# A change to a kernel

A Trainium2 kernel in raw Bass. Each change is traced through the code before it is run; then its result is given, and at the end why.

## The inputs

From the reference program:

~~~python
kernel_name = 'mk_flamingo_gated_d2_seqx_r4_9d2ee8'
~~~

The reference program's inputs, by name, type and shape:

~~~text
x: float32 [4, 512, 256]
ctx_1024: float32 [4, 512, 256]
g_xattn: float32 [2]
g_ffn: float32 [2]
L0_xattn_Wq: float32 [256, 256]
L0_xattn_bq: float32 [256]
L0_xattn_Wk: float32 [256, 256]
L0_xattn_bk: float32 [256]
L0_xattn_Wv: float32 [256, 256]
L0_xattn_bv: float32 [256]
L0_xattn_rel_emb: float32 [16, 249]
L0_ffn_W1: float32 [256, 1024]
L0_ffn_b1: float32 [1024]
L0_ffn_quantum_phases: float32 [1024]
L0_ffn_quantum_weights_real: float32 [1024]
L0_ffn_quantum_weights_imag: float32 [1024]
L0_ffn_W2: float32 [1024, 256]
L0_ffn_b2: float32 [256]
L1_xattn_Wq: float32 [256, 256]
L1_xattn_bq: float32 [256]
L1_xattn_Wk: float32 [256, 256]
L1_xattn_bk: float32 [256]
L1_xattn_Wv: float32 [256, 256]
L1_xattn_bv: float32 [256]
L1_xattn_Wo: float32 [256, 256]
L1_xattn_bo: float32 [256]
L1_ffn_ln_gamma: float32 [256]
L1_ffn_ln_beta: float32 [256]
L1_ffn_mu: float32 [256, 16, 16]
L1_ffn_scale: float32 [1]
L1_ffn_w1: float32 [16, 256, 64]
L1_ffn_b1: float32 [16, 64]
L1_ffn_w2: float32 [16, 64, 256]
L1_ffn_b2: float32 [16, 256]
~~~

## The kernel

This version passes the check below. Parts that the changes do not touch are left out, as marked.

~~~python
from contextlib import ExitStack
import concourse.bass as bass
from concourse import mybir
F32 = mybir.dt.float32
F32R = mybir.dt.float32r
BF16 = mybir.dt.bfloat16
FP16 = mybir.dt.float16
ALU = mybir.AluOpType
ACT = mybir.ActivationFunctionType
AX = mybir.AxisListType
P = 128
B, S, D = 4, 512, 256
H = 16
DH = D // H
TOK = B * S
NT = TOK // P
QT = S // P
KC = D // P
F = 1024
FT = F // P
E_, SL, HID = 16, 16, 64
ES = E_ * SL
# ... lines 23 to 60 left out
            def _(pool):
                for sem in self.sems:
                    pool.sem_clear(sem)
# ... lines 64 to 66 left out
    def sb(self, name, shape, dt=F32):
        return self.ctx.enter_context(self.nc.sbuf_tensor(name, shape, dt))
# ... lines 69 to 80 left out
    chain, sin_in, sin_out, tanh_done = s("ld_chain"), s("ld_sinin"), s("ld_sinout"), s("ld_tanh")
# ... lines 82 to 84 left out
        def sb(name, shape, dt=F32):
            return local.enter_context(nc.sbuf_tensor(name, shape, dt))
# ... lines 87 to 89 left out
        turned = [local.enter_context(nc.psum_tensor(f"turned{i}", [P, 512], F32)) for i in range(4)]
# ... lines 91 to 150 left out
            def _(pool):
                pool.memset(k.ident[:, :], 0.0).then_inc(zeroed, 1)
                pool.memset(antif[:, :], 0.0).then_inc(zeroed, 1)
                pool.memset(k.ones[:, :], 1.0).then_inc(zeroed, 1)
                pool.wait_ge(zeroed, 3)
                pool.affine_select(out=k.ident[:, :], in_=k.ident[:, :], compare_op=ALU.not_equal, fill=1.0,
                                   base=0, pattern=[[-1, P]], channel_multiplier=1).then_inc(diag, 1)
                pool.affine_select(out=antif[:, :], in_=antif[:, :], compare_op=ALU.not_equal, fill=1.0,
                                   base=1 - P, pattern=[[1, P]], channel_multiplier=1).then_inc(diag, 1)
                pool.wait_ge(diag, 2)
                pool.tensor_scalar(k.anti[:, :], antif[:, :], 1.0, 0.0, ALU.mult, ALU.add).then_inc(ident_done, 1)
                pool.tensor_scalar(k.identb[:, :], k.ident[:, :], 1.0, 0.0, ALU.mult, ALU.add).then_inc(ident_done, 1)
                pool.wait_ge(ident_done, 2)
            @block.tensor
            def _(pe):
                pe.wait_ge(diag, 2)
                pe.wait_ge(loaded, LOADS)
                for n in range(4):
                    for ic in range(KC):
                        for oc in range(KC):
                            last = pe.transpose(turned[n][:, ic * D + oc * P:ic * D + oc * P + P],
                                                wraw[:, n, oc, ic * P:ic * P + P], k.ident[:, :])
                    last.then_inc(wt_ready, 1)
# ... lines 174 to 176 left out
                def then(ins):
                    step[0] += 1
                    ins.then_inc(chain, 1)
                    dve.wait_ge(chain, step[0])
# ... lines 181 to 222 left out
    stats, aggr, eps_done, sd_done, rstd_done, normed, turned, taken = map(
        s, ("stats", "aggr", "eps", "sd", "rstd", "normed", "turned", "taken"))
    AHEAD_BANKS = 2 * KC
    with ExitStack() as local:
        def sb(n, shape, dt=F32):
            return local.enter_context(nc.sbuf_tensor(f"{name}_{n}", shape, dt))
        st = sb("st", [P, NT, 6])
# ... lines 230 to 233 left out
        xn = sb("xn", [P, 2, QT, D])
# ... lines 235 to 263 left out
            def _(act):
                act.sem_inc(taken, AHEAD_BANKS)
                if norm:
                    act.wait_ge(eps_done, 1)
                    act.activation(sd[:, :], var[:, :], ACT.Sqrt).then_inc(sd_done, 1)
                with act.Fori(0, B // 2) as i:
                    for e in range(2):
                        for c in range(KC):
                            act.wait_ge(turned, i * 2 * KC + e * KC + c + 1 + AHEAD_BANKS)
                            act.activation(dst[:, c, bass.ds(i * 2 * S + e * S, S)], bank[e][c][:, :],
                                           ACT.Copy).then_inc(taken, 1)
            @block.tensor
            def _(pe):
                pe.sem_inc(turned, AHEAD_BANKS)
                with pe.Fori(0, B // 2) as i:
                    for e in range(2):
                        pe.wait_ge(normed, i * 2 * QT + e * QT + QT)
                        pe.wait_ge(taken, i * 2 * KC + e * KC + KC)
                        for c in range(KC):
                            for j in range(QT):
                                last = pe.transpose(bank[e][c][:, j * P:j * P + P],
                                                    xn[:, e, j, c * P:c * P + P], k.ident[:, :])
                            last.then_inc(turned, 1)
def project_phase(k, layer):
# ... lines 288 to 290 left out
    stored = [s(f"stored{u}") for u in range(2 * KC)]
# ... lines 292 to 294 left out
    scale = (DH ** -0.5, 1.0)
    moving = (k.hT, k.ctxT)
    RING = 2 * KC
    with ExitStack() as local:
        def sb(n, shape, dt=F32):
            return local.enter_context(nc.sbuf_tensor(f"pr{layer}_{n}", shape, dt))
# ... lines 301 to 305 left out
        bank = [local.enter_context(nc.psum_tensor(f"pr{layer}_bank{i}", [P, S], F32)) for i in range(RING)]
        vbank = [local.enter_context(nc.psum_tensor(f"pr{layer}_vbank{i}", [P, D], F32)) for i in range(2)]
# ... lines 308 to 374 left out
            def _(sp):
                for u in range(RING):
                    sp.sem_inc(stored[u], 16)
                with sp.Fori(0, B) as b:
                    for u, (w, c) in enumerate(units):
                        sp.wait_ge(low_done, b * RING + u + 1 + RING)
                        sp.dma_start(k.parts[w].ap()[:, c * P:c * P + P, bass.ds(b * S, S)].rearrange("n p t -> p n t"),
                                     part[:, u, :, :]).then_inc(stored[u], 16)
                for u in range(RING):
                    sp.wait_ge(stored[u], 16 * (B + 1))
def attention_phase(k, layer):
# ... lines 386 to 395 left out
    max_made, max_taken, scores_made, exp_done = map(s, ("maxmade", "maxtaken", "scores", "exp"))
# ... lines 397 to 399 left out
    ones_done = s("ones")
# ... lines 401 to 404 left out
    with ExitStack() as local:
        def sb(n, shape, dt=F32):
            return local.enter_context(nc.sbuf_tensor(f"at{layer}_{n}", shape, dt))
# ... lines 408 to 411 left out
        mx = sb("mx", [P, 2, NT])
# ... lines 413 to 439 left out
        with nc.Block() as block:
# ... lines 441 to 471 left out
            def _(pe):
                pe.sem_inc(pv_done, RING)
                def maxima(i, d, j):
                    buf, b = d // B % STACKS, d % B
                    if b == 0 and j == 0:
                        pe.wait_ge(stack_in[buf], i * (LOADS * 16) + (d // BODY + 1) * LOADS * 16)
                    g, m = divmod(j, MG)
                    if m == 0:
                        pe.wait_ge(max_taken, i * (BODY * MGU) + d * MGU + g + 1)
                    mm = pe.matmul(mbank[g % 2][:, m, :], qs[0:KROWS, buf, b * S + j * P:b * S + j * P + P],
                                   ks[0:KROWS, buf, b * S:b * S + S], start=True, stop=True)
                    if m == MG - 1:
                        mm.then_inc(max_made, 1)
# ... lines 485 to 500 left out
                def values(i, d, kt):
# ... lines 502 to 511 left out
                    for qt in range(QT):
                        pe.matmul(obank[buf][:, qt * 64:qt * 64 + VW], hi(buf, kt, qt), k.v[:, b * QT + kt, h, :],
                                  start=kt == 0 and qt == 0, stop=False, skip_group_check=True)
                        mm = pe.matmul(obank[buf][:, qt * 64:qt * 64 + VLO], remn[:, buf, kt, qt * P:qt * P + P],
                                       k.v[:, b * QT + kt, h, 0:VLO], start=False, stop=kt == QT - 1,
                                       skip_group_check=True)
# ... lines 518 to 528 left out
                def slot(i, c, now, ahead):
# ... lines 530 to 542 left out
            def _(act):
                act.sem_inc(exp_done, 2)
                act.sem_inc(out_taken, 2)
                def exp(i, d, kt):
# ... lines 547 to 561 left out
                def slot(i, c, now, ahead):
# ... lines 563 to 571 left out
            def _(dve):
                dve.sem_inc(max_taken, 2)
                def maxima(i, d, g):
                    dve.wait_ge(max_made, i * (BODY * MGU) + d * MGU + g + 1)
                    buf, t = d // B % 2, d % B * QT + g * MG
                    if biased:
                        dve.memset(tick[:, g:g + 1], 0.0)
                        for m in range(MG):
                            end = (g * MG + m) * P + S
                            last = slab[:, d // B % STACKS, end - 1:end]
                            back = bass.AP(slab, last.offset, [list(last.ap[0]), [-1, S]])
# ... lines 583 to 589 left out
                def negate(a, i, c, buf):
# ... lines 591 to 608 left out
                def slot(i, c, now, ahead):
# ... lines 610 to 619 left out
            def _(pool):
# ... lines 621 to 631 left out
                def remainders(i, d):
                    for kt in range(QT):
                        if not on_dve(d, kt):
                            pool.wait_ge(exp_done, i * (BODY * QT) + d * QT + kt + 1 + 2)
# ... lines 636 to 640 left out
                def slot(i, c, now, ahead):
# ... lines 642 to 649 left out
def combine(k, dve, chain_sem, start, t, out, gate):
    parts = k.oraw[:, t, :, 1:VW].rearrange("p h (n d) -> p h d n", n=3)
    dve.tensor_reduce(k.osum[:, t % 2, :, :], parts, AX.X, ALU.add).then_inc(chain_sem, 1)
    dve.reciprocal(k.orec[:, t % 2, :], k.oraw[:, t, :, 0]).then_inc(chain_sem, 1)
    dve.wait_ge(chain_sem, start + 2)
    rec = k.orec[:, t % 2, :].unsqueeze(2).to_broadcast([P, H, DH])
# ... lines 656 to 658 left out
def residual0_phase(k, a):
    nc = k.nc
    chain, w_in = k.sem("r0_chain"), k.sem("r0_w")
    with nc.Block() as block:
        @block.sync
        def _(sp):
            sp.dma_start(k.w1[:, :, :], a["L0_ffn_W1"].rearrange("(c p) f -> p c f", p=P)).then_inc(w_in, 16)
            sp.dma_start(k.w2[:, :, :], a["L0_ffn_W2"].rearrange("(c p) d -> p c d", p=P)).then_inc(w_in, 16)
            sp.wait_ge(w_in, 32)
        @block.vector
        def _(dve):
            n = 0
            for t in range(NT):
                o = k.o[:, t % 2, :]
                n = combine(k, dve, chain, n, t, o, None)
                dve.wait_ge(chain, n)
                dve.scalar_tensor_tensor(out=k.x[:, t, :], in0=o, scalar=k.gate[:, 0:1], in1=k.x[:, t, :],
                                         op0=ALU.mult, op1=ALU.add)
def residual1_phase(k):
    nc = k.nc
    chain, turned, turned_out, made, added = (k.sem("r1_" + n) for n in ("chain", "turned", "turnedout", "made", "added"))
    with ExitStack() as local:
        oT = local.enter_context(nc.sbuf_tensor("r1_oT", [P, 2, KC, P], F32))
        tb = [local.enter_context(nc.psum_tensor(f"r1_tb{i}", [P, KC, P], F32)) for i in range(2)]
        yb = [local.enter_context(nc.psum_tensor(f"r1_yb{i}", [P, D], F32)) for i in range(2)]
        with nc.Block() as block:
            @block.vector
            def _(dve):
                n = 0
                for t in range(NT + 2):
                    if t < NT:
                        if t >= 2:
                            dve.wait_ge(turned, t - 1)
                        n = combine(k, dve, chain, n, t, k.o[:, t % 2, :], None)
                    if t >= 2:
                        u = t - 2
                        dve.wait_ge(made, u + 1)
                        dve.scalar_tensor_tensor(out=k.x[:, u, :], in0=yb[u % 2][:, :], scalar=k.gate[:, 1:2],
                                                 in1=k.x[:, u, :], op0=ALU.mult, op1=ALU.add).then_inc(added, 1)
            @block.gpsimd
            def _(pool):
                for t in range(NT):
                    pool.wait_ge(added, t + 1)
                    pool.tensor_tensor(k.x[:, t, :], k.x[:, t, :], k.bob[:, :], ALU.add)
            @block.scalar
            def _(act):
                for t in range(NT):
                    act.wait_ge(turned, t + 1)
                    if t >= 2:
                        act.wait_ge(made, t - 1)
                    act.activation(oT[:, t % 2], tb[t % 2][:, :, :], ACT.Copy).then_inc(turned_out, 1)
            @block.tensor
            def _(pe):
                for t in range(NT + 1):
                    if t < NT:
                        pe.wait_ge(chain, 3 * t + 3)
                        if t >= 2:
                            pe.wait_ge(turned_out, t - 1)
                        for c in range(KC):
                            last = pe.transpose(tb[t % 2][:, c, :], k.o[:, t % 2, c * P:c * P + P], k.ident[:, :])
                        last.then_inc(turned, 1)
                    if t >= 1:
                        u = t - 1
                        pe.wait_ge(turned_out, u + 1)
                        if u >= 2:
                            pe.wait_ge(added, u - 1)
                        for c in range(KC):
                            last = pe.matmul(yb[u % 2][:, :], oT[:, u % 2, c, :], k.wt1[:, 3, c, :],
                                             start=c == 0, stop=c == KC - 1)
                        last.then_inc(made, 1)
def ffn_phase(k):
    nc = k.nc
    s = lambda n: k.sem("ff_" + n)
    h_made, turns_done, whole_done, frac_done, sin_done, mixed, act_done, y_made, y_taken = map(
        s, ("hmade", "turns", "whole", "frac", "sin", "mixed", "act", "ymade", "ytaken"))
    with ExitStack() as local:
        def sb(n, shape, dt=F32):
            return local.enter_context(nc.sbuf_tensor("ff_" + n, shape, dt))
        turns, whole, frac, sine, mix, hid = (sb(n, [P, 2, S]) for n in ("turns", "whole", "frac", "sine", "mix", "hid"))
        hb = [local.enter_context(nc.psum_tensor(f"ff_hb{i}", [P, S], F32)) for i in range(4)]
        yb = [local.enter_context(nc.psum_tensor(f"ff_yb{i}", [P, D], F32)) for i in range(QT)]
        with nc.Block() as block:
            @block.tensor
            def _(pe):
                pe.sem_inc(y_made, 2)
                with pe.Fori(0, B) as b:
                    def hidden(f):
                        pe.wait_ge(mixed, b * FT + f + 1)
                        for c in range(KC):
                            last = pe.matmul(hb[f % 4][:, :], k.w1[:, c, f * P:f * P + P],
                                             k.hT[:, c, bass.ds(b * S, S)], start=c == 0, stop=c == KC - 1)
                        last.then_inc(h_made, 1)
                    def second(f):
# ... lines 752 to 754 left out
                        for j in range(QT):
                            last = pe.matmul(yb[j][:, :], hid[:, f % 2, j * P:j * P + P], k.w2[:, f, :],
                                             start=f == 0, stop=f == FT - 1, skip_group_check=True)
                        last.then_inc(y_made, 1)
# ... lines 759 to 765 left out
            def _(act):
                with act.Fori(0, B) as b:
                    def sines(f):
                        act.wait_ge(frac_done, b * FT + f + 1)
                        act.activation(sine[:, f % 2, :], frac[:, f % 2, :], ACT.Sin, scale=SIN_SCALE)\
                            .then_inc(sin_done, 1)
                    def relus(f):
                        act.wait_ge(mixed, b * FT + f + 1 + 4)
                        act.wait_ge(y_made, b * FT + f + 1)
                        act.activation(hid[:, f % 2, :], mix[:, f % 2, :], ACT.Relu, bias=k.b1c[:, f:f + 1])\
                            .then_inc(act_done, 1)
                    for f in range(FT + 2):
                        if f < FT:
                            act.wait_ge(h_made, b * FT + f + 1)
                            act.activation(turns[:, f % 2, :], hb[f % 4][:, :], ACT.Identity,
                                           bias=k.phase[:, f:f + 1], scale=0.1 / TWO_PI).then_inc(turns_done, 1)
# ... lines 782 to 786 left out
            def _(dve):
                dve.sem_inc(mixed, 4)
                dve.sem_inc(y_taken, 1)
                with dve.Fori(0, B) as b:
                    def mixes(f):
# ... lines 792 to 794 left out
                        dve.scalar_tensor_tensor(out=mix[:, f % 2, :], in0=sine[:, f % 2, :],
                                                 scalar=k.coef[:, f:f + 1], in1=hb[f % 4][:, :],
                                                 op0=ALU.mult, op1=ALU.add).then_inc(mixed, 1)
                    for f in range(FT + 1):
                        if f < FT:
                            dve.wait_ge(turns_done, b * FT + f + 1)
                            dve.tensor_scalar(whole[:, f % 2, :], turns[:, f % 2, :], ROUND, ROUND,
                                              ALU.add, ALU.subtract).then_inc(whole_done, 1)
# ... lines 803 to 808 left out
                    for j in range(QT):
                        t = bass.ds(b * QT + j, 1)
                        xt = tile_of(k.x, t)
                        ins = dve.scalar_tensor_tensor(out=xt, in0=yb[j][:, :], scalar=k.gate[:, 2:3], in1=xt,
                                                       op0=ALU.mult, op1=ALU.add)
                        ins.then_inc(y_taken, 1)
            @block.gpsimd
            def _(pool):
                with pool.Fori(0, B) as b:
                    for j in range(QT):
                        pool.wait_ge(y_taken, b * QT + j + 2)
                        t = bass.ds(b * QT + j, 1)
                        xt = tile_of(k.x, t)
                        pool.tensor_tensor(xt, xt, k.b2b[:, :], ALU.add)
# ... lines 823 to 830 stand in the diff
        def sb(n, shape, dt=F32):
            return local.enter_context(nc.sbuf_tensor("mn_" + n, shape, dt))
        st = sb("st", [P, NT, 6])
        mv = sb("mv", [P, NT, 2])
        mv2 = sb("mv2", [P, NT, 2])
        var = sb("var", [P, 2, NT])
        sd = sb("sd", [P, 2, NT])
        rstd = sb("rstd", [P, 2, NT])
        norm2 = sb("norm2", [P, NT])
        norm = sb("norm", [P, NT])
        unit = sb("unit", [P, NT])
        junk = sb("junk", [P, D])
        xu = sb("xu", [P, 2, QT, D])
        sq = sb("sq", [P, KC, ES])
        munorm = sb("munorm", [P, ES])
        murec = sb("murec", [P, ES])
        mub = local.enter_context(nc.psum_tensor("mn_mub", [P, ES], F32))
        bank = [local.enter_context(nc.psum_tensor(f"mn_bank{i}", [P, S], F32)) for i in range(2 * KC)]
        with nc.Block() as block:
            @block.vector
            def _(dve):
                n = [0]
                def then(*instructions):
                    for ins in instructions:
                        n[0] += 1
# ... lines 856 to 862 stand in the diff
                dve.tensor_tensor(sq[:, :, :], k.mu[:, :, :], k.mu[:, :, :], ALU.mult).then_inc(mu_sq, 1)
                for m, (src, mvs) in enumerate(((k.x, mv), (k.xn, mv2))):
                    if m == 1:
                        stats(k.xn, mv2)
# ... lines 867 to 878 stand in the diff
                then(*[dve.tensor_tensor(k.mu[:, c, :], k.mu[:, c, :], murec[:, :], ALU.mult) for c in range(KC)])
                dve.wait_ge(sqrt_out, 4)
                then(dve.tensor_scalar(norm[:, :], norm[:, :], NORM_EPS, None, ALU.max))
                then(dve.reciprocal(unit[:, :], norm[:, :]))
                then(dve.tensor_scalar(unit[:, :], unit[:, :], k.scale[:, 0:1], None, ALU.mult))
                for t in range(NT):
# ... lines 885 to 891 stand in the diff
                for m in range(2):
                    act.wait_ge(sqrt_in, m + 1)
                    act.activation(sd[:, m, :], var[:, m, :], ACT.Sqrt).then_inc(sqrt_out, 1)
                act.wait_ge(mu_sum, 1)
                act.activation(munorm[:, :], mub[:, :], ACT.Sqrt).then_inc(sqrt_out, 1)
                for t in range(NT):
# ... lines 898 to 904 stand in the diff
                for b in range(B):
                    for c in range(KC):
                        act.wait_ge(turned, b * KC + c + 1)
                        act.activation(k.hT[:, c, b * S:b * S + S], bank[(b % 2) * KC + c][:, :], ACT.Copy)\
                            .then_inc(taken, 1)
            @block.tensor
            def _(pe):
                pe.wait_ge(mu_sq, 1)
                for c in range(KC):
                    last = pe.matmul(mub[:, :], k.ones[:, :], sq[:, c, :], start=c == 0, stop=c == KC - 1)
                last.then_inc(mu_sum, 1)
                for b in range(B):
                    pe.wait_ge(unit_done, b * QT + QT)
                    if b >= 2:
                        pe.wait_ge(taken, (b - 1) * KC)
                    for c in range(KC):
                        for j in range(QT):
# ... lines 922 to 931 stand in the diff
                sp.dma_start(k.gamma[:, :], row(a["L1_ffn_ln_gamma"])).then_inc(w_in, 16)
                sp.dma_start(k.beta[:, :], row(a["L1_ffn_ln_beta"])).then_inc(w_in, 16)
def experts_phase(k, a, out):
    nc = k.nc
# ... lines 936 to 947 stand in the diff
        def ps(n, shape, dt=F32):
# ... lines 949 to 1136 stand in the diff
        k.x = k.sb("x", [P, NT, D])
        k.gate = k.sb("gate", [P, 4])
        k.ident = k.sb("ident", [P, P])
        k.identb = k.sb("identb", [P, P], BF16)
        k.anti = k.sb("anti", [P, P], F32R)
        k.ones = k.sb("ones", [P, P])
        k.wt1 = k.sb("wt1", [P, 4, KC, D])
        k.bqk = k.sb("bqk", [P, 2, 2, KC])
        k.bvb = k.sb("bvb", [P, 2, D])
        k.bob = k.sb("bob", [P, D])
        k.b2b = k.sb("b2b", [P, D])
        k.b1c = k.sb("b1c", [P, FT])
        k.phase = k.sb("phase", [P, FT])
        k.coef = k.sb("coef", [P, FT])
        k.scale = k.sb("scale", [P, 1])
        k.b1e = k.sb("b1e", [HID, E_])
        k.ext_dram = nc.dram_tensor("ext_bias", (H, EXT), F32, kind="Internal")
        k.parts = [nc.dram_tensor(f"{w}_parts", (3, D, TOK), BF16, kind="Internal") for w in ("query", "key")]
        k.eo_dram = nc.dram_tensor("expert_out", (B, ES, D), F32, kind="Internal")
        k.ctxT = k.sb("ctxT", [P, KC, TOK])
        with nc.sbuf_tensor("v0", [P, NT, H, VW], BF16) as k.v:
            with nc.sbuf_tensor("hT0", [P, KC, TOK], F32) as k.hT, nc.sbuf_tensor("w0", [P, 3, KC, D], F32) as k.w0:
                with nc.sbuf_tensor("ctxin", [P, NT, D], F32) as k.ctxin:
                    load_phase(k, a)
                    turn_phase(k, "tc", k.ctxin, k.ctxT, False)
                turn_phase(k, "t0", k.x, k.hT, True)
                project_phase(k, 0)
            with nc.sbuf_tensor("oraw0", [P, NT, H, VW], F32) as k.oraw:
                attention_phase(k, 0)
                with nc.sbuf_tensor("o0", [P, 2, D], F32) as k.o, nc.sbuf_tensor("osum0", [P, 2, H, DH], F32) as k.osum, \
                        nc.sbuf_tensor("orec0", [P, 2, H], F32) as k.orec, \
                        nc.sbuf_tensor("w1", [P, KC, F], F32) as k.w1, nc.sbuf_tensor("w2", [P, FT, D], F32) as k.w2, \
                        nc.sbuf_tensor("hT1", [P, KC, TOK], F32) as k.hT:
                    residual0_phase(k, a)
                    turn_phase(k, "t1", k.x, k.hT, True)
                    ffn_phase(k)
        k.clear_sems()
        with nc.sbuf_tensor("v1", [P, NT, H, VW], BF16) as k.v:
            with nc.sbuf_tensor("hT2", [P, KC, TOK], F32) as k.hT:
                turn_phase(k, "t2", k.x, k.hT, True)
                project_phase(k, 1)
            with nc.sbuf_tensor("oraw1", [P, NT, H, VW], F32) as k.oraw:
                attention_phase(k, 1)
# ... lines 1180 to 1186 stand in the diff
            experts_phase(k, a, out)
_OUT = ((B, S, D), "float32")
def kernel(**inputs):
    import numpy as np
    from concourse import bacc
    from concourse.bass_utils import run_bass_kernel_spmd
    nc = bacc.Bacc("TRN2", target_bir_lowering=False, num_devices=1)
    arrays, a = {}, {}
    for name, value in inputs.items():
        array = np.ascontiguousarray(value)
        arrays[f"in_{name}"] = array
        a[name] = nc.dram_tensor(f"in_{name}", array.shape, mybir.dt.from_np(array.dtype), kind="ExternalInput").ap()
# ... lines 1199 to 1202 left out
~~~

## The check

Each version is built for the chip and then run in the instruction-level simulator with its race detector on. The run must end, and the outputs must be finite and agree with the reference within bounds. A version can fail by a data race, a semaphore race, a deadlock, NaN or inf, wrong values, a read of memory that it has not written, or a refusal by the build. The simulator fills memory that was never written with NaN and refuses most reads of bytes that still belong to an earlier tile.

## Change 1, to the kernel above

~~~diff
--- before.py
+++ after.py
@@ -823,8 +823,8 @@
 def norm_phase(k, a):
     nc = k.nc
     s = lambda n: k.sem("mn_" + n)
-    chain, sqrt_in, sqrt_out, scaled, squares, unit_done, turned, taken, done = map(
-        s, ("chain", "sqrtin", "sqrtout", "scaled", "squares", "unit", "turned", "taken", "done"))
+    chain, sqrt_in, sqrt_out, scaled, squares, unit_done, turned, taken = map(
+        s, ("chain", "sqrtin", "sqrtout", "scaled", "squares", "unit", "turned", "taken"))
     mu_sq, mu_sum, mu_done = s("musq"), s("musum"), s("mu")
     xn_at, w_in = s("xnat"), s("w")
     with ExitStack() as local:
@@ -856,7 +856,7 @@
                         ins.then_inc(chain, 1)
                     dve.wait_ge(chain, n[0])
                 def stats(src, mv):
-                    then(*[dve.bn_stats(st[:, t, :], src[:, t, 0:D]) for t in range(NT)])
+                    then(*[dve.bn_stats(st[:, t, :], src[:, t, :]) for t in range(NT)])
                     then(*[dve.bn_aggr(mv[:, t, :], st[:, t, :]) for t in range(NT)])
                 stats(k.x, mv)
                 dve.wait_ge(w_in, 48)
@@ -867,12 +867,12 @@
                     dve.tensor_scalar(var[:, m, :], mvs[:, :, 1], LN_EPS, None, ALU.add).then_inc(sqrt_in, 1)
                     dve.wait_ge(sqrt_out, m + 1)
                     then(dve.reciprocal(rstd[:, m, :], sd[:, m, :]))
-                    then(*[dve.tensor_scalar(k.xn[:, t, 0:D], src[:, t, 0:D], mvs[:, t, 0:1],
+                    then(*[dve.tensor_scalar(k.xn[:, t, :], src[:, t, :], mvs[:, t, 0:1],
                                              rstd[:, m, t:t + 1], ALU.subtract, ALU.mult) for t in range(NT)])
-                then(*[dve.tensor_tensor(k.xn[:, t, 0:D], k.xn[:, t, 0:D], k.gamma[:, :], ALU.mult)
+                then(*[dve.tensor_tensor(k.xn[:, t, :], k.xn[:, t, :], k.gamma[:, :], ALU.mult)
                        for t in range(NT)])
                 for t in range(NT):
-                    dve.tensor_tensor(k.xn[:, t, 0:D], k.xn[:, t, 0:D], k.beta[:, :], ALU.add).then_inc(xn_at, 1)
+                    dve.tensor_tensor(k.xn[:, t, :], k.xn[:, t, :], k.beta[:, :], ALU.add).then_inc(xn_at, 1)
                 dve.wait_ge(sqrt_out, 3)
                 then(dve.tensor_scalar(munorm[:, :], munorm[:, :], NORM_EPS, None, ALU.max))
                 then(dve.reciprocal(murec[:, :], munorm[:, :]))
@@ -885,7 +885,7 @@
                     b, j = divmod(t, QT)
                     if b >= 2 and j == 0:
                         dve.wait_ge(turned, KC * (b - 1))
-                    dve.tensor_scalar(xu[:, b % 2, j, :], k.xn[:, t, 0:D], unit[:, t:t + 1], None, ALU.mult)\
+                    dve.tensor_scalar(xu[:, b % 2, j, :], k.xn[:, t, :], unit[:, t:t + 1], None, ALU.mult)\
                         .then_inc(unit_done, 1)
             @block.scalar
             def _(act):
@@ -898,7 +898,7 @@
                     act.wait_ge(xn_at, t + 1)
                     if t:
                         act.wait_ge(squares, t)
-                    act.activation(junk[:, :], k.xn[:, t, 0:D], ACT.Square, accum_out=norm2[:, t:t + 1])\
+                    act.activation(junk[:, :], k.xn[:, t, :], ACT.Square, accum_out=norm2[:, t:t + 1])\
                         .then_inc(squares, 1)
                 act.wait_ge(squares, NT)
                 act.activation(norm[:, :], norm2[:, :], ACT.Sqrt).then_inc(sqrt_out, 1)
@@ -922,10 +922,6 @@
                             last = pe.transpose(bank[(b % 2) * KC + c][:, j * P:j * P + P],
                                                 xu[:, b % 2, j, c * P:c * P + P], k.ident[:, :])
                         last.then_inc(turned, 1)
-            @block.gpsimd
-            def _(pool):
-                pool.memset(k.xn[:, :, D:D + 1], 1.0).then_inc(done, 1)
-                pool.wait_ge(done, 1)
             @block.sync
             def _(sp):
                 sp.dma_start(k.mu[:, :, :], a["L1_ffn_mu"].rearrange("(c p) e s -> p c (e s)", p=P)).then_inc(w_in, 16)
@@ -936,12 +932,13 @@
     s = lambda n: k.sem("me_" + n)
     EC = ES // P
     EH = E_ // EC
-    lg_made, mx_done, mxT_made, mxT_out, rows_in = map(s, ("logits", "mx", "mxT", "mxTout", "rows"))
-    shifted, disp_done, comb_done = map(s, ("shifted", "disp", "comb"))
-    slot_made, rec_done, slot_norm, slotT_made, slotT_out = map(s, ("slot", "rec", "slotnorm", "slotT", "slotTout"))
-    hid_made, gelu_done, exp_made, exp_out, stored, back = map(s, ("hid", "gelu", "exp", "expout", "stored", "back"))
-    w_in, cst, comb_made, comb_rec, added, out_stored = map(s, ("w", "cst", "combmade", "combrec", "added", "outstored"))
-    so_one = s("soone")
+    lg_made, mx_done, exp_done = map(s, ("logits", "mx", "exp"))
+    disp_turned, disp_out, comb_turned, comb_out = map(s, ("dispT", "dispout", "combT", "combout"))
+    slot_made, slot_norm, slotT_made, slotT_out = map(s, ("slot", "slotnorm", "slotT", "slotTout"))
+    rec_done, sums_done = map(s, ("rec", "sums"))
+    hid_made, gelu_done, out_made, out_copied, back = map(s, ("hid", "gelu", "out", "outcopied", "back"))
+    stored = [s(f"stored{c}") for c in range(EC)]
+    w_in, ones_done, comb_made, added, out_stored = map(s, ("w", "ones", "combmade", "added", "outstored"))
     with ExitStack() as local:
         def sb(n, shape, dt=F32):
             return local.enter_context(nc.sbuf_tensor("me_" + n, shape, dt))
@@ -949,188 +946,210 @@
             return local.enter_context(nc.psum_tensor("me_" + n, shape, dt))
         ew1 = sb("ew1", [P, KC, E_, HID])
         ew2 = sb("ew2", [HID + 1, E_, D])
-        mx = sb("mx", [P, B, QT + EC])
-        mxT = sb("mxT", [B * (QT + EC), P])
-        rows = sb("rows", [1, B * (QT + EC), P])
-        ones = sb("ones", [1, P])
-        disp = sb("disp", [P, 2, QT, ES])
+        mxs = sb("mxs", [P, B, EC])
+        mxt = sb("mxt", [P, B, QT])
+        sums = sb("sums", [P, B, EC])
+        sumt = sb("sumt", [P, B, QT])
+        recs = sb("recs", [P, B, EC])
+        rect = sb("rect", [P, B, QT])
+        scale = sb("scale", [P, B, QT])
+        eslot = sb("eslot", [P, EC, S])
+        etok = sb("etok", [P, 2, QT, ES])
+        disp = sb("disp", [P, QT, ES])
         comb = sb("comb", [P, B, EC, S])
-        rec = sb("rec", [P, B, EC])
-        slot = sb("slot", [P, 2, D])
+        slot = sb("slot", [P, EC, D])
         slotT = sb("slotT", [P, KC, E_, B, SL])
         hid = sb("hid", [HID + 1, E_, B * SL])
         eo = sb("eo", [B * SL, E_, D])
-        so = sb("so", [P, B, EC, D + 1])
-        crec = sb("crec", [P, NT])
-        lga = ps("lga", [P, QT, ES])
-        lgb = ps("lgb", [P, EC, S])
-        acc = [ps(f"acc{i}", [P, 512]) for i in range(2)]
-        tp = [ps(f"tp{i}", [P, 512]) for i in range(2)]
-        def logits(pe, b, stop):
-            for j in range(QT):
-                t = b * QT + j
-                for c in range(KC):
-                    pe.matmul(lga[:, j, :], k.hT[:, c, t * P:t * P + P], k.mu[:, c, :],
-                              start=c == 0, stop=stop and c == KC - 1, skip_group_check=True)
-            for e in range(EC):
-                for c in range(KC):
-                    last = pe.matmul(lgb[:, e, :], k.mu[:, c, e * P:e * P + P], k.hT[:, c, b * S:b * S + S],
-                                     start=c == 0, stop=stop and c == KC - 1, skip_group_check=True)
-            return last
+        so = sb("so", [P, EC, B, D])
+        lgs = ps("lgs", [P, EC, S])
+        lgt = ps("lgt", [P, QT, ES])
+        tr = ps("tr", [P, 2, 512])
+        acc = ps("acc", [P, EC, D])
+        tp = ps("tp", [P, KC, EC, P])
+        hb = [tr[:, i, :] for i in range(2)]
+        ob = [lgs[:, 0, :], lgs[:, 1, :]]
+        cb = [tr[:, 0, :], tr[:, 1, :], lgt[:, 0:2, :].rearrange("p a s -> p (a s)"),
+              lgt[:, 2:4, :].rearrange("p a s -> p (a s)")]
         with nc.Block() as block:
             @block.tensor
             def _(pe):
-                for b in range(B):
+                def logits(b):
                     if b:
-                        pe.wait_ge(mx_done, 2 * b)
-                    logits(pe, b, True).then_inc(lg_made, 1)
-                pe.wait_ge(mx_done, 2 * B)
-                pe.transpose(tp[0][0:B * (QT + EC), 0:P], mx[:, :, :].rearrange("p b n -> p (b n)"),
-                             k.ident[:, :]).then_inc(mxT_made, 1)
-                pe.wait_ge(rows_in, 16)
-                pe.wait_ge(cst, 2)
-                for b in range(B):
+                        pe.wait_ge(exp_done, 2 * b - 1)
+                    for e in range(EC):
+                        for c in range(KC):
+                            last = pe.matmul(lgs[:, e, :], k.mu[:, c, e * P:e * P + P], k.hT[:, c, b * S:b * S + S],
+                                             start=c == 0, stop=c == KC - 1)
+                    last.then_inc(lg_made, 1)
                     if b:
-                        pe.wait_ge(disp_done, b)
-                        pe.wait_ge(comb_done, b)
-                    r0 = b * (QT + EC)
+                        pe.wait_ge(exp_done, 2 * b)
                     for j in range(QT):
                         t = b * QT + j
                         for c in range(KC):
-                            pe.matmul(lga[:, j, :], k.hT[:, c, t * P:t * P + P], k.mu[:, c, :],
-                                      start=c == 0, stop=False, skip_group_check=True)
-                        pe.matmul(lga[:, j, :], ones[:, :], rows[:, r0 + QT:r0 + QT + EC, :]
-                                  .rearrange("p n t -> p (n t)"), start=False, stop=True, skip_group_check=True)
+                            last = pe.matmul(lgt[:, j, :], k.hT[:, c, t * P:t * P + P], k.mu[:, c, :],
+                                             start=c == 0, stop=c == KC - 1)
+                    last.then_inc(lg_made, 1)
+                def turn_slots(b):
+                    pe.wait_ge(slot_norm, (b + 1) * EC)
+                    if b:
+                        pe.wait_ge(slotT_out, b)
                     for e in range(EC):
                         for c in range(KC):
-                            pe.matmul(lgb[:, e, :], k.mu[:, c, e * P:e * P + P], k.hT[:, c, b * S:b * S + S],
-                                      start=c == 0, stop=False, skip_group_check=True)
-                        last = pe.matmul(lgb[:, e, :], ones[:, :], rows[:, r0:r0 + QT, :]
-                                         .rearrange("p n t -> p (n t)"), start=False, stop=True,
-                                         skip_group_check=True)
-                    last.then_inc(shifted, 1)
-                    pe.wait_ge(disp_done, b + 1)
+                            last = pe.transpose(tp[:, c, e, :], slot[:, e, c * P:c * P + P], k.ident[:, :])
+                    last.then_inc(slotT_made, 1)
+                logits(0)
+                for b in range(B):
+                    pe.wait_ge(exp_done, 2 * b + 1)
+                    if b:
+                        pe.wait_ge(comb_out, b)
+                    for j in range(QT):
+                        for e in range(EC):
+                            last = pe.transpose(tr[:, j // 2, j % 2 * ES + e * P:j % 2 * ES + e * P + P],
+                                                eslot[:, e, j * P:j * P + P], k.ident[:, :])
+                    last.then_inc(disp_turned, 1)
+                    if b + 1 < B:
+                        logits(b + 1)
+                    if b:
+                        turn_slots(b - 1)
+                    pe.wait_ge(exp_done, 2 * b + 2)
+                    pe.wait_ge(disp_out, b + 1)
                     for e in range(EC):
-                        n = b * EC + e
-                        if n >= 2:
-                            pe.wait_ge(slot_norm, n - 1)
                         for j in range(QT):
-                            last = pe.matmul(acc[e][:, 0:D + 1], disp[:, b % 2, j, e * P:e * P + P],
-                                             k.xn[:, b * QT + j, :], start=j == 0, stop=j == QT - 1)
+                            last = pe.transpose(tr[:, e, j * P:j * P + P], etok[:, b % 2, j, e * P:e * P + P],
+                                                k.ident[:, :])
+                    last.then_inc(comb_turned, 1)
+                    if b:
+                        pe.wait_ge(slot_norm, b * EC)
+                    for e in range(EC):
+                        for j in range(QT):
+                            last = pe.matmul(acc[:, e, :], disp[:, j, e * P:e * P + P], k.xn[:, b * QT + j, :],
+                                             start=j == 0, stop=j == QT - 1)
                         last.then_inc(slot_made, 1)
-                    for e in range(EC):
-                        n = b * EC + e
-                        pe.wait_ge(slot_norm, n + 1)
-                        if n >= 2:
-                            pe.wait_ge(slotT_out, n - 1)
+                turn_slots(B - 1)
+                pe.wait_ge(slotT_out, B)
+                pe.wait_ge(comb_out, B)
+                pe.wait_ge(w_in, 64)
+                pe.wait_ge(ones_done, 1)
+                for e in range(E_ + 2):
+                    if e < E_:
+                        if e >= 2:
+                            pe.wait_ge(gelu_done, e - 1)
                         for c in range(KC):
-                            last = pe.transpose(tp[e][:, c * P:c * P + P], slot[:, e, c * P:c * P + P], k.ident[:, :])
-                        last.then_inc(slotT_made, 1)
-                pe.wait_ge(slotT_out, B * EC)
-                pe.wait_ge(w_in, 64)
-                for e in range(E_):
+                            last = pe.matmul(hb[e % 2][0:HID, 0:B * SL], ew1[:, c, e, :],
+                                             slotT[:, c, e, :, :].rearrange("p b s -> p (b s)"),
+                                             start=c == 0, stop=c == KC - 1)
+                        last.then_inc(hid_made, 1)
                     if e >= 2:
-                        pe.wait_ge(gelu_done, e - 1)
-                    for c in range(KC):
-                        last = pe.matmul(acc[e % 2][0:HID, 0:B * SL], ew1[:, c, e, :],
-                                         slotT[:, c, e, :, :].rearrange("p b s -> p (b s)"),
-                                         start=c == 0, stop=c == KC - 1)
-                    last.then_inc(hid_made, 1)
-                pe.wait_ge(cst, 2)
-                for e in range(E_):
-                    pe.wait_ge(gelu_done, e + 1)
-                    if e >= 2:
-                        pe.wait_ge(exp_out, e - 1)
-                    pe.matmul(tp[e % 2][0:B * SL, 0:D], hid[:, e, :], ew2[:, e, :], start=True, stop=True)\
-                        .then_inc(exp_made, 1)
+                        u = e - 2
+                        pe.wait_ge(gelu_done, u + 1)
+                        if u >= 2:
+                            pe.wait_ge(out_copied, u - 1)
+                        pe.matmul(ob[u % 2][0:B * SL, 0:D], hid[:, u, :], ew2[:, u, :], start=True, stop=True)\
+                            .then_inc(out_made, 1)
                 pe.wait_ge(gelu_done, E_)
-                pe.wait_ge(so_one, 1)
-                pe.wait_ge(back, 16 * B)
+                pe.wait_ge(back, 16 * EC)
                 for t in range(NT):
                     b, j = divmod(t, QT)
-                    if t >= 2:
-                        pe.wait_ge(added, t - 1)
+                    if t >= 4:
+                        pe.wait_ge(added, t - 3)
                     for e in range(EC):
-                        last = pe.matmul(acc[t % 2][:, 0:D + 1], comb[:, b, e, j * P:j * P + P], so[:, b, e, :],
+                        last = pe.matmul(cb[t % 4][:, 0:D], comb[:, b, e, j * P:j * P + P], so[:, e, b, :],
                                          start=e == 0, stop=e == EC - 1)
                     last.then_inc(comb_made, 1)
             @block.vector
             def _(dve):
-                dve.memset(ones[:, :], 1.0).then_inc(cst, 1)
-                dve.memset(hid[HID:HID + 1, :, :], 1.0).then_inc(cst, 1)
+                dve.memset(hid[HID:HID + 1, :, :], 1.0).then_inc(ones_done, 1)
+                def maxima(b):
+                    dve.wait_ge(lg_made, 2 * b + 1)
+                    dve.tensor_reduce(mxs[:, b, :], lgs[:, :, :], AX.X, ALU.max, negate=True).then_inc(mx_done, 1)
+                    dve.wait_ge(lg_made, 2 * b + 2)
+                    dve.tensor_reduce(mxt[:, b, :], lgt[:, :, :], AX.X, ALU.max, negate=True).then_inc(mx_done, 1)
+                maxima(0)
                 for b in range(B):
-                    dve.wait_ge(lg_made, b + 1)
-                    dve.tensor_reduce(mx[:, b, 0:QT], lga[:, :, :], AX.X, ALU.max, negate=True).then_inc(mx_done, 1)
-                    dve.tensor_reduce(mx[:, b, QT:QT + EC], lgb[:, :, :], AX.X, ALU.max, negate=True)\
-                        .then_inc(mx_done, 1)
-                for b in range(B):
+                    dve.wait_ge(disp_turned, b + 1)
+                    if b:
+                        dve.wait_ge(slot_made, b * EC)
+                    dve.tensor_copy(disp[:, :, :].rearrange("p j s -> p (j s)"),
+                                    tr[:, :, :].rearrange("p a s -> p (a s)")).then_inc(disp_out, 1)
+                    dve.reciprocal(recs[:, b, :], sums[:, b, :]).then_inc(rec_done, 1)
+                    if b + 1 < B:
+                        maxima(b + 1)
+                    if b:
+                        dve.wait_ge(slotT_made, b)
+                    dve.wait_ge(rec_done, b + 1)
+                    dve.wait_ge(slot_made, (b + 1) * EC)
                     for e in range(EC):
-                        n = b * EC + e
-                        dve.wait_ge(slot_made, n + 1)
-                        dve.reciprocal(rec[:, b, e:e + 1], acc[e][:, D:D + 1]).then_inc(rec_done, 1)
-                        dve.wait_ge(rec_done, n + 1)
-                        if n >= 2:
-                            dve.wait_ge(slotT_made, n - 1)
-                        dve.tensor_scalar(slot[:, e, :], acc[e][:, 0:D], rec[:, b, e:e + 1], None, ALU.mult)\
+                        dve.tensor_scalar(slot[:, e, :], acc[:, e, :], recs[:, b, e:e + 1], None, ALU.mult)\
                             .then_inc(slot_norm, 1)
+                dve.wait_ge(exp_done, 2 * B)
+                dve.reciprocal(rect[:, :, :], sumt[:, :, :]).then_inc(sums_done, 1)
+                dve.wait_ge(sums_done, 1)
+                dve.tensor_scalar(scale[:, :, :], rect[:, :, :], k.gate[:, 3:4], None, ALU.mult).then_inc(sums_done, 1)
                 for e in range(E_):
-                    dve.wait_ge(exp_made, e + 1)
-                    dve.tensor_copy(eo[:, e, :], tp[e % 2][0:B * SL, 0:D]).then_inc(exp_out, 1)
+                    dve.wait_ge(out_made, e + 1)
+                    dve.tensor_copy(eo[:, e, :], ob[e % 2][0:B * SL, 0:D]).then_inc(out_copied, 1)
+                dve.wait_ge(sums_done, 2)
                 for t in range(NT):
+                    b, j = divmod(t, QT)
                     dve.wait_ge(comb_made, t + 1)
-                    dve.reciprocal(crec[:, t:t + 1], acc[t % 2][:, D:D + 1]).then_inc(comb_rec, 1)
-                    dve.wait_ge(comb_rec, 2 * t + 1)
-                    dve.tensor_scalar(crec[:, t:t + 1], crec[:, t:t + 1], k.gate[:, 3:4], None, ALU.mult)\
-                        .then_inc(comb_rec, 1)
-                    dve.wait_ge(comb_rec, 2 * t + 2)
-                    dve.scalar_tensor_tensor(out=k.x[:, t, :], in0=acc[t % 2][:, 0:D], scalar=crec[:, t:t + 1],
+                    dve.scalar_tensor_tensor(out=k.x[:, t, :], in0=cb[t % 4][:, 0:D], scalar=scale[:, b, j:j + 1],
                                              in1=k.x[:, t, :], op0=ALU.mult, op1=ALU.add).then_inc(added, 1)
             @block.scalar
             def _(act):
-                act.wait_ge(mxT_made, 1)
-                act.activation(mxT[:, :], tp[0][0:B * (QT + EC), 0:P], ACT.Copy).then_inc(mxT_out, 1)
+                def take_slots(b):
+                    act.wait_ge(slotT_made, b + 1)
+                    for c in range(KC):
+                        last = act.activation(slotT[:, c, :, b, :], tp[:, c, :, :].rearrange("p h (e s) -> p (h e) s", s=SL),
+                                              ACT.Copy)
+                    last.then_inc(slotT_out, 1)
                 for b in range(B):
-                    act.wait_ge(shifted, b + 1)
+                    act.wait_ge(mx_done, 2 * b + 1)
+                    if b:
+                        act.wait_ge(disp_turned, b)
+                    for e in range(EC):
+                        last = act.activation(eslot[:, e, :], lgs[:, e, :], ACT.Exp, bias=mxs[:, b, e:e + 1],
+                                              accum_out=sums[:, b, e:e + 1])
+                    last.then_inc(exp_done, 1)
+                    act.wait_ge(mx_done, 2 * b + 2)
                     if b >= 2:
-                        act.wait_ge(slot_made, (b - 1) * EC)
-                    act.activation(disp[:, b % 2, :, :], lga[:, :, :], ACT.Exp).then_inc(disp_done, 1)
-                    act.activation(comb[:, b, :, :], lgb[:, :, :], ACT.Exp).then_inc(comb_done, 1)
-                    for e in range(EC):
-                        act.wait_ge(slotT_made, b * EC + e + 1)
-                        for c in range(KC):
-                            last = act.activation(slotT[:, c, e * EH:e * EH + EH, b, :],
-                                                  tp[e][:, c * P:c * P + P].rearrange("p (e s) -> p e s", e=EH),
-                                                  ACT.Copy)
-                        last.then_inc(slotT_out, 1)
+                        act.wait_ge(comb_turned, b - 1)
+                    for j in range(QT):
+                        last = act.activation(etok[:, b % 2, j, :], lgt[:, j, :], ACT.Exp, bias=mxt[:, b, j:j + 1],
+                                              accum_out=sumt[:, b, j:j + 1])
+                    last.then_inc(exp_done, 1)
+                    if b:
+                        take_slots(b - 1)
+                    act.wait_ge(comb_turned, b + 1)
+                    act.activation(comb[:, b, :, :], tr[:, :, :], ACT.Copy).then_inc(comb_out, 1)
+                take_slots(B - 1)
                 for e in range(E_):
                     act.wait_ge(hid_made, e + 1)
-                    act.activation(hid[0:HID, e, :], acc[e % 2][0:HID, 0:B * SL], ACT.Gelu, bias=k.b1e[:, e:e + 1])\
+                    act.activation(hid[0:HID, e, :], hb[e % 2][0:HID, 0:B * SL], ACT.Gelu, bias=k.b1e[:, e:e + 1])\
                         .then_inc(gelu_done, 1)
-            @block.gpsimd
-            def _(pool):
-                pool.memset(so[:, :, :, D:D + 1], 1.0).then_inc(so_one, 1)
             @block.sync
             def _(sp):
-                sp.dma_start(ew1[:, 0], a["L1_ffn_w1"][:, 0:P, :].rearrange("e p h -> p e h")).then_inc(w_in, 16)
-                sp.dma_start(ew1[:, 1], a["L1_ffn_w1"][:, P:D, :].rearrange("e p h -> p e h")).then_inc(w_in, 16)
+                for c in range(KC):
+                    sp.dma_start(ew1[:, c], a["L1_ffn_w1"][:, c * P:c * P + P, :].rearrange("e p h -> p e h"))\
+                        .then_inc(w_in, 16)
                 sp.dma_start(ew2[0:HID], a["L1_ffn_w2"].rearrange("e h d -> h e d")).then_inc(w_in, 16)
                 sp.dma_start(ew2[HID:HID + 1].rearrange("p e d -> p (e d)"),
                              a["L1_ffn_b2"].rearrange("(a e) d -> a (e d)", a=1)).then_inc(w_in, 16)
-                sp.wait_ge(mxT_out, 1)
-                sp.dma_start(rows[:, :, :].rearrange("p n t -> p (n t)"), mxT[:, :]).then_inc(rows_in, 16)
-                sp.wait_ge(exp_out, E_)
-                for b in range(B):
-                    sp.dma_start(k.eo_dram.ap()[b].rearrange("(e s) d -> s e d", s=SL),
-                                 eo[b * SL:b * SL + SL, :, :]).then_inc(stored, 16)
-                sp.wait_ge(stored, 16 * B)
-                for b in range(B):
-                    sp.dma_start(so[:, b, :, 0:D], k.eo_dram.ap()[b].rearrange("(c p) d -> p c d", p=P))\
+                for c in range(EC):
+                    sp.wait_ge(out_copied, (c + 1) * EH)
+                    for b in range(B):
+                        sp.dma_start(k.eo_dram.ap()[b, c * P:c * P + P, :].rearrange("(e s) d -> s e d", s=SL),
+                                     eo[b * SL:b * SL + SL, c * EH:c * EH + EH, :]).then_inc(stored[c], 16)
+                for c in range(EC):
+                    sp.wait_ge(stored[c], 16 * B)
+                    sp.dma_start(so[:, c], k.eo_dram.ap()[:, c * P:c * P + P, :].rearrange("b p d -> p b d"))\
                         .then_inc(back, 16)
-                for t in range(NT):
-                    sp.wait_ge(added, t + 1)
+                for t in range(0, NT, 2):
+                    sp.wait_ge(added, t + 2)
                     b, j = divmod(t, QT)
-                    sp.dma_start(out[b, j * P:j * P + P, :], k.x[:, t, :]).then_inc(out_stored, 16)
-                sp.wait_ge(out_stored, 16 * NT)
+                    sp.dma_start(out[b, j * P:(j + 2) * P, :].rearrange("(t p) d -> p t d", p=P), k.x[:, t:t + 2, :])\
+                        .then_inc(out_stored, 16)
+                sp.wait_ge(out_stored, 16 * NT // 2)
 def flamingo_kernel(nc, a, out):
     with ExitStack() as ctx:
         k = Core(nc, ctx)
@@ -1180,7 +1199,7 @@
                 with nc.sbuf_tensor("o1", [P, 2, D], F32) as k.o, nc.sbuf_tensor("osum1", [P, 2, H, DH], F32) as k.osum, \
                         nc.sbuf_tensor("orec1", [P, 2, H], F32) as k.orec:
                     residual1_phase(k)
-        with nc.sbuf_tensor("xn", [P, NT, D + 1], F32) as k.xn, nc.sbuf_tensor("hT3", [P, KC, TOK], F32) as k.hT, \
+        with nc.sbuf_tensor("xn", [P, NT, D], F32) as k.xn, nc.sbuf_tensor("hT3", [P, KC, TOK], F32) as k.hT, \
                 nc.sbuf_tensor("mu", [P, KC, ES], F32) as k.mu, nc.sbuf_tensor("gamma", [P, D], F32) as k.gamma, \
                 nc.sbuf_tensor("beta", [P, D], F32) as k.beta:
             norm_phase(k, a)
~~~

### Trace

1. Hunks in order.
   - `norm_phase` drops semaphore `done`. `0:D` slices of `k.xn` and its sources become `:`. The Pool `memset(k.xn[:, :, D:D + 1], 1.0)` is removed.
   - `experts_phase` semaphores are renamed, and `stored` becomes two semaphores.
   - SBUF: `rows`, `mx`, `mxT`, `ones`, `rec`, `crec` go. `mxs`, `mxt`, `sums`, `sumt`, `recs`, `rect`, `scale`, `eslot`, `etok` arrive. `disp`, `so` and `slot` change shape or use.
   - PSUM: `lgs`, `lgt`, `tr`, `acc`, `tp`, with aliases `hb`, `ob`, `cb`.
   - PE, DVE, ACT and SP programs are rewritten, and Pool's is removed.
   - `xn` becomes `[P, NT, D]`.

2. Space. PSUM per partition: `lgs` 2*512*4 = 4096 B, `lgt` 4*256*4 = 4096, `tr` 4096, `acc` 2*256*4 = 2048, `tp` 2*2*128*4 = 2048. The sum is 16384 B, exactly 8 banks, and no matmul slice crosses one (`lgt[:, j, :]` is 1 KiB). In SBUF, `rows` alone frees 4*6*128*4 = 12 KiB and `disp` halves from 8 to 4 KiB, while `eslot` adds 4 KiB and `etok` 8 KiB. `so` and `xn` each shrink slightly. Net growth is negative.

3. Removed Pool work. The column `D` of `xn` and of `so` held ones for the row sums. Does anything still read it? The new matmuls read `k.xn[:, b * QT + j, :]` with width D and `so[:, e, b, :]` with width D; the sums come from `accum_out`. No reader remains, and `done` has no other wait.

4. Softmax algebra. `lgs` is [slot, token]; `mxs` is the negated max over tokens, so `eslot` is the dispatch numerator, `sums` its token sum, and `recs` multiplies slot rows of `acc`. `lgt` is [token, slot]; `sumt[:, b, j]` is the slot sum per token, and `scale[:, b, j:j + 1]` multiplies token rows at the end. Transposing `eslot` into column `j*256 + e*128` of `tr` matches `disp[:, j, e*P:...]`. Transposing `etok` into `tr[:, e, j*P:...]` matches `comb[:, b, e, j*P:...]`. Both are the needed lhsT layouts.

5. Trip b=0. PE `logits(0)` gives `lg_made` 1, then 2. DVE gives `mx_done` 1, 2. ACT waits 1, fills `eslot`, `exp_done` 1; waits 2, fills `etok[0]`, `exp_done` 2. PE waits `exp_done` 1, turns into `tr`, `disp_turned` 1. `logits(1)` waits 1 before `lgs` and 2 before `lgt`. DVE's own read of each precedes ACT's through `mx_done`, so both readers are finished. DVE copies `tr`, `disp_out` 1; PE waits for that and overwrites `tr`, `comb_turned` 1; ACT copies, `comb_out` 1. `acc` is filled, `slot_made` 2.

6. Is `recs` from `sums` ordered? DVE has no `exp_done` wait there, but `disp_turned >= 1` follows PE's `pe.wait_ge(exp_done, 2 * b + 1)`, and that increment is on the last ACTIVATE of both sums. ACT's queue is strict FIFO according to the Trainium skill's PSUM page, and the e=0 ACTIVATE precedes on it. FIFO issue alone does not spell out completion. The old code used the same last-of-several increment for `slotT_out`, which shows the idiom is not new; the skill's GPSIMD completion warning concerns Pool cores, not ACT. This stays a small residual uncertainty rather than a finding.

7. Trip b=1. PE waits `exp_done` 3; ACT needs `mx_done` 3 from `maxima(1)`, which needs `lg_made` 3, already given in b=0. `comb_out >= 1` frees `tr`. `eslot` reuse waits `disp_turned` 1. `logits(2)` waits `exp_done` 3 and 4. Could ACT be stuck in `take_slots(0)` before giving 4? No: the `exp_done` increment precedes `take_slots(b - 1)`. `turn_slots(0)` waits `slot_norm` 2; DVE b=0 reaches it after `maxima(1)` (`lg_made` 4) and `slot_made` 2. Then `slotT_made` 1, and ACT gives `slotT_out` 1. PE waits `exp_done` 4 and `disp_out` 2; DVE's copy needs `disp_turned` 2 and `slot_made` 2, both given. No cycle.

8. Reuse in b=2 and b=3. `etok[0]` waits `comb_turned` 1. `disp` waits `slot_made` b*2. `slot` waits `slotT_made` b. `tp` waits `slotT_out` b. `acc` waits `slot_norm` b*2. At b=3 there is no further `logits`; PE waits `exp_done` 8, the final value. `turn_slots(3)` needs `slot_norm` 8, whose DVE waits are `slotT_made` 3 and `slot_made` 8, already posted. `slotT_out` and `comb_out` both reach 4.

9. Group flags. `acc` e=0 and e=1 share a bank, so `start` for e=1 clears e=0's bits. Is e=0 still accumulating? The loop over j ends before e=1 starts, and clearing bits leaves data. `lgt` slices behave likewise, which makes the dropped `skip_group_check` harmless: no two groups are open in a bank.

10. Bank sharing between engines. DVE reads `acc` only after both groups (`slot_made` (b+1)*2). ACT on `lgs` beside DVE on `lgt` uses different banks. `tr` passes PE, DVE, PE, ACT under `disp_turned`, `disp_out`, `comb_turned`, `comb_out`.

11. Expert trips. `hb` aliases `tr` after `comb_out` 4. At e=0,1 the banks are free; e=2 waits `gelu_done` 1. `ob` aliases `lgs`, last read before `exp_done` 7, and PE has waited 8. u=2 waits `out_copied` 1; the last trip e=17 has u=15, waiting 14. `hid` row 64 is set under `ones_done`, weights under `w_in` 64 (four DMAs). `slotT`'s input merge `(h e)` has strides 128 = 8*16, so it is one legal dim, giving expert e*8+local.

12. DRAM round trip. `out_copied` 8 and 16 gate the halves; each `stored[c]` gets four DMAs, waited at 64, the full total. `so[:, c]` takes [P, 4, 256], matching `b p d -> p b d`. `back` is waited at 32, the total of two.

13. Combine. `cb[0..1]` on `tr` follows `gelu_done` 16; `cb[2..3]` on `lgt` follows `exp_done` 8. t=4 waits `added` 1, t=15 waits 12. `scale` is read after `sums_done` 2, and `rect` after `exp_done` 8. Stores at t=0,2,..,14 wait `added` t+2; j is 0 or 2, inside one batch. The end wait is 16*16//2 = 128 for eight DMAs.

14. Weighing. No step found a fault. The riskiest new access is the `tr` bank pair passing between PE, DVE and ACT, closed by `pe.wait_ge(disp_out, b + 1)` and `pe.wait_ge(comb_out, b)`. The residual risk is a builder rule or the accumulator completion of step 6. The forecast is that the version should pass.

Verdict before the run: it passes the check (chance of passing: 87 in 100).

### Result

The version passed the check.

## Why change 1 passed

A near version failed with a semaphore race:

~~~text
SemaphoreRace: SP (I-12714) waits for semaphore $114 me_stored >= 64, which can be met by SP (I-12704) (incremented it to 16), SP (I-12705) (incremented it to 32), SP (I-12706) (incremented it to 48), SP (I-12707) (incremented it to 64) and also by SP (I-12709) (incremented it to 80), SP (I-12710) (incremented it to 96), SP (I-12711) (incremented it to 112), SP (I-12712) (incremented it to 128): on hardware the wait may pass after either.
~~~

From that version to this one:

~~~diff
--- before.py
+++ after.py
@@ -937,6 +937,6 @@
     slot_made, slot_norm, slotT_made, slotT_out = map(s, ("slot", "slotnorm", "slotT", "slotTout"))
     rec_done, sums_done = map(s, ("rec", "sums"))
-    hid_made, gelu_done, out_made, out_copied, stored, back = map(
-        s, ("hid", "gelu", "out", "outcopied", "stored", "back"))
+    hid_made, gelu_done, out_made, out_copied, back = map(s, ("hid", "gelu", "out", "outcopied", "back"))
+    stored = [s(f"stored{c}") for c in range(EC)]
     w_in, ones_done, comb_made, added, out_stored = map(s, ("w", "ones", "combmade", "added", "outstored"))
     with ExitStack() as local:
@@ -1140,7 +1140,7 @@
                     for b in range(B):
                         sp.dma_start(k.eo_dram.ap()[b, c * P:c * P + P, :].rearrange("(e s) d -> s e d", s=SL),
-                                     eo[b * SL:b * SL + SL, c * EH:c * EH + EH, :]).then_inc(stored, 16)
+                                     eo[b * SL:b * SL + SL, c * EH:c * EH + EH, :]).then_inc(stored[c], 16)
                 for c in range(EC):
-                    sp.wait_ge(stored, 16 * B * (c + 1))
+                    sp.wait_ge(stored[c], 16 * B)
                     sp.dma_start(so[:, c], k.eo_dram.ap()[:, c * P:c * P + P, :].rearrange("b p d -> p b d"))\
                         .then_inc(back, 16)
~~~

The place that could most easily have broken is the DRAM round trip of the expert outputs. SP issues four stores for c=0 after `out_copied` reaches 8 and four for c=1 after it reaches 16. It issues all eight before its first wait on a store, so both halves can be in flight together.

The near version counted all eight on one `stored` and waited at `16 * B * (c + 1)`. Its message lists increments 16 to 64 from I-12704 to I-12707, and 80 to 128 from I-12709 to I-12712, and either set of four may satisfy I-12714's wait for 64. The Trainium skill's DMA page gives the same rule: engines finish independently, so a later DMA's partial increments can fill an earlier one's count. The load of `so[:, 0]` could then read `eo_dram` rows not yet written (likely consequence, not run).

Here `.then_inc(stored[c], 16)` gives each half its own semaphore, and `sp.wait_ge(stored[c], 16 * B)` waits for 64, the full total of its four stores. The kernel before the change was protected by waiting for the total of its single `stored`. `w_in` at 64, `back` at 32 and `out_stored` at 128 are also waited for at full totals.

The trace in hindsight. The forecast was right. Step 12 decided it: four stores per `stored[c]`, waited at 64, "the full total". It counts correctly but does not state why a partial wait on a shared semaphore would fail, and step 14 names the `tr` banks as the riskiest access instead of this round trip. Step 6 left open whether the last ACTIVATE's increment covers both accumulator outputs in `sums`; the run shows the simulator and its race detector accept that, and settles nothing about the chip. The PSUM total of 16384 B, exactly eight banks, was accepted by the build.

To carry over. When a change splits one batch of DMAs into parts that are waited for separately while all are in flight, check that each part has its own semaphore and that every wait counts all increments of that semaphore that are ordered neither after the wait nor after the increments it counts.
